# Chunk-parallel recurrent scan with a convergence test and fallback passes: ordering of the Pool squares across passes, side work in the repeated output pass, and the form of the tolerance comparison

A Trainium2 kernel in raw Bass, reviewed for correctness before it was run.

## The reference

~~~python
import numpy as np
import jax
import jax.numpy as jnp
def _softmax(x, axis=-1):
    return jax.nn.softmax(x, axis=axis)
def _gelu(x):
    return jax.nn.gelu(x, approximate=True)
def _silu(x):
    return jax.nn.silu(x)
def _sigmoid(x):
    return jax.nn.sigmoid(x)
def _layernorm(x, axis=-1, eps=1e-05):
    m = jnp.mean(x, axis=axis, keepdims=True)
    v = jnp.var(x, axis=axis, keepdims=True)
    return (x - m) / jnp.sqrt(v + eps)
def _scatter_add(tgt, idx, src, axis=0):
    return tgt.at[idx].add(src)
def _segment_sum(src, seg, n):
    return jax.ops.segment_sum(src, seg, n)
kernel_name = 'mk_prb_d1_jaxref_r8_68d156'
def setup_inputs(seed: int=0):
    np.random.seed(seed)
    _w = jnp.asarray
    def _L0_attn_setup():
        import jax, jax.numpy as jnp
        import numpy as np
        EPS = 1e-06
        def rms(z):
            return z / jnp.sqrt(jnp.mean(z * z, axis=-1, keepdims=True) + EPS)
        def polar_orthogonal(W, iters=12):
            X = W / (jnp.linalg.norm(W) + 1e-08)
            def body(X, _):
                Xn = 1.5 * X - 0.5 * (X @ X.T @ X)
                return (Xn, None)
            X, _ = jax.lax.scan(body, X, None, length=iters)
            return X
        def _reference_tuple_inner(x, Wq, Wv, Wc, identity, W_lh, W_rh):
            B, T, C = x.shape
            O_lh = polar_orthogonal(W_lh)
            O_rh = polar_orthogonal(W_rh)
            q = jnp.einsum('btc,dc->btd', x, Wq)
            v = jnp.einsum('btc,dc->btd', x, Wv)
            def step(h, q_t):
                h_new = rms(h @ O_lh.T + q_t @ O_rh.T)
                return (h_new, h_new)
            h0 = jnp.broadcast_to(identity, (B, C))
            _, qs = jax.lax.scan(step, h0, jnp.swapaxes(q, 0, 1))
            qs = jnp.swapaxes(qs, 0, 1)
            Y = jnp.einsum('btc,dc->btd', qs * v, Wc)
            return (Y, qs)
        key = jax.random.key(seed)
        ks = jax.random.split(key, 8)
        B, T, C = (4, 512, 128)
        s = 1.0 / np.sqrt(C)
        x = jax.random.normal(ks[0], (B, T, C), dtype=jnp.float32)
        Wq = jax.random.normal(ks[1], (C, C), dtype=jnp.float32) * s
        Wv = jax.random.normal(ks[2], (C, C), dtype=jnp.float32) * s
        Wc = jax.random.normal(ks[3], (C, C), dtype=jnp.float32) * s
        identity = jax.random.uniform(ks[4], (C,), dtype=jnp.float32)
        W_lh = jax.random.normal(ks[5], (C, C), dtype=jnp.float32) * s
        W_rh = jax.random.normal(ks[6], (C, C), dtype=jnp.float32) * s
        return {'x': x, 'Wq': Wq, 'Wv': Wv, 'Wc': Wc, 'identity': identity, 'W_lh': W_lh, 'W_rh': W_rh}
    _L0_attn_in = _L0_attn_setup()
    def _L0_ffn_setup():
        import jax, jax.numpy as jnp
        import numpy as np
        INPUT_SIZE = 128
        OUTPUT_SIZE = 128
        key = jax.random.key(seed)
        kx, kt, kp, ktn, kpn = jax.random.split(key, 5)
        x = jax.random.normal(kx, (8, 256, INPUT_SIZE), dtype=jnp.float32)
        theta = jax.random.normal(kt, (INPUT_SIZE, OUTPUT_SIZE), dtype=jnp.float32) * 0.02
        phi = jax.random.normal(kp, (INPUT_SIZE, OUTPUT_SIZE), dtype=jnp.float32) * 0.02
        theta_noise = jax.random.normal(ktn, (INPUT_SIZE, OUTPUT_SIZE), dtype=jnp.float32) * 0.01
        phi_noise = jax.random.normal(kpn, (INPUT_SIZE, OUTPUT_SIZE), dtype=jnp.float32) * 0.01
        return {'x': x, 'theta': theta, 'phi': phi, 'theta_noise': theta_noise, 'phi_noise': phi_noise}
    _L0_ffn_in = _L0_ffn_setup()
    _d = {'L0_attn_x': _L0_attn_in['x'], 'L0_attn_Wq': _L0_attn_in['Wq'], 'L0_attn_Wv': _L0_attn_in['Wv'], 'L0_attn_Wc': _L0_attn_in['Wc'], 'L0_attn_identity': _L0_attn_in['identity'], 'L0_attn_W_lh': _L0_attn_in['W_lh'], 'L0_attn_W_rh': _L0_attn_in['W_rh'], 'L0_ffn_theta': _L0_ffn_in['theta'], 'L0_ffn_phi': _L0_ffn_in['phi'], 'L0_ffn_theta_noise': _L0_ffn_in['theta_noise'], 'L0_ffn_phi_noise': _L0_ffn_in['phi_noise']}
    _x0 = _d['L0_attn_x']
    _d['L0_attn_x'] = jax.random.normal(jax.random.fold_in(jax.random.key(seed), 1), (8, 512, 128), dtype=_x0.dtype)
    del _x0
    return _d
def reference(L0_attn_x, L0_attn_Wq, L0_attn_Wv, L0_attn_Wc, L0_attn_identity, L0_attn_W_lh, L0_attn_W_rh, L0_ffn_theta, L0_ffn_phi, L0_ffn_theta_noise, L0_ffn_phi_noise):
    def _L0_attn_ref(x, Wq, Wv, Wc, identity, W_lh, W_rh):
        import jax, jax.numpy as jnp
        import numpy as np
        EPS = 1e-06
        def rms(z):
            return z / jnp.sqrt(jnp.mean(z * z, axis=-1, keepdims=True) + EPS)
        def polar_orthogonal(W, iters=12):
            X = W / (jnp.linalg.norm(W) + 1e-08)
            def body(X, _):
                Xn = 1.5 * X - 0.5 * (X @ X.T @ X)
                return (Xn, None)
            X, _ = jax.lax.scan(body, X, None, length=iters)
            return X
        def _reference_tuple_inner(x, Wq, Wv, Wc, identity, W_lh, W_rh):
            B, T, C = x.shape
            O_lh = polar_orthogonal(W_lh)
            O_rh = polar_orthogonal(W_rh)
            q = jnp.einsum('btc,dc->btd', x, Wq)
            v = jnp.einsum('btc,dc->btd', x, Wv)
            def step(h, q_t):
                h_new = rms(h @ O_lh.T + q_t @ O_rh.T)
                return (h_new, h_new)
            h0 = jnp.broadcast_to(identity, (B, C))
            _, qs = jax.lax.scan(step, h0, jnp.swapaxes(q, 0, 1))
            qs = jnp.swapaxes(qs, 0, 1)
            Y = jnp.einsum('btc,dc->btd', qs * v, Wc)
            return (Y, qs)
        return _reference_tuple_inner(x, Wq, Wv, Wc, identity, W_lh, W_rh)[0]
    def _L0_ffn_ref(x, theta, phi, theta_noise, phi_noise):
        import jax, jax.numpy as jnp
        import numpy as np
        INPUT_SIZE = 128
        OUTPUT_SIZE = 128
        real = jnp.einsum('bti,io->bto', x, jnp.cos(theta + theta_noise))
        imag = jnp.einsum('bti,io->bto', x, jnp.sin(phi + phi_noise))
        return jnp.sqrt(real * real + imag * imag)
    x = L0_attn_x
    xn = _layernorm(x, axis=-1)
    x = x + _L0_attn_ref(xn, L0_attn_Wq, L0_attn_Wv, L0_attn_Wc, L0_attn_identity, L0_attn_W_lh, L0_attn_W_rh) + _L0_ffn_ref(xn, L0_ffn_theta, L0_ffn_phi, L0_ffn_theta_noise, L0_ffn_phi_noise)
    return x
_drawn_inputs = setup_inputs
def setup_inputs(seed=0):
    import zlib
    import numpy as np
    out = dict(_drawn_inputs(seed))
    spreads = {}
    factors = {'L0_attn_identity': 4.661, 'L0_ffn_theta': 8.0, 'L0_ffn_theta_noise': 8.0}
    for name, (base, spread) in spreads.items():
        noise = np.random.default_rng([zlib.crc32(name.encode()), seed]).standard_normal(out[name].shape)
        drawn = base * np.exp(spread * noise) if base else spread * noise
        out[name] = jnp.asarray(drawn.astype(out[name].dtype))
    for name, factor in factors.items():
        out[name] = (out[name] * factor).astype(out[name].dtype)
    return out
~~~

## The kernel before

This version failed with a data race:

~~~text
RaceCondition: Single-core race (core 0)
WRITE(Q0) without proper synchronization with prior op WRITE(Q0) which is Pool instruction #264, but this WRITE is only synchronized with Pool instructions through #263.
Prior Instruction I-705 :  PL TensorTensor wait:S[r_ready0]>=R[Pool_tmp_702] out=[dt.float32@Q0_set:[[128, 128], [1, 128]]] in=[dt.float32@EDGE_R0_set:[[132, 128], [33, 4], [1, 32]], dt.float32@EDGE_R0_set:[[132, 128], [33, 4], [1, 32]]] op=AluOpType.mult  update:S[q_ready0]++1
Current Instruction I-617 :  PL TensorTensor wait:S[r_ready0]>=R[Pool_tmp_614] out=[dt.float32@Q0_set:[[128, 128], [1, 128]]] in=[dt.float32@RT_set:[[4096, 128], [1, 128]], dt.float32@RT_set:[[4096, 128], [1, 128]]] op=AluOpType.mult  update:S[q_ready0]++1
~~~

~~~python
from contextlib import ExitStack
import math
import concourse.bass as bass
from concourse import mybir
ALU = mybir.AluOpType
ACT = mybir.ActivationFunctionType
F32 = mybir.dt.float32
I32 = mybir.dt.int32
BF16 = mybir.dt.bfloat16
AX = mybir.AxisListType
LN_EPS = 1e-5
RMS_EPS = 1e-6
NORM_EPS = 1e-8
POLAR_ITERS = 12
STEPS = 16
WARM = 4
TOL = 4e-6
FIRST = 4
GUESSES = WARM - 1
TWO_PI_A = 6.28125
TWO_PI_B = 0.0019350051879882812
TWO_PI_C = 2.0 * math.pi - TWO_PI_A - TWO_PI_B
ROUND = 12582912.0
SIN_MAX = 3.1415925
SIN_ITERS = 2
LN_ITER = 1
def bass_layer(nc, x, Wq, Wv, Wc, identity, W_lh, W_rh, theta, phi, theta_noise, phi_noise, out):
    B, T, C = x.shape
    P = C
    NCHUNK = T // STEPS
    GROUPS = B * NCHUNK // P
    GB = B // GROUPS
    TILES = GROUPS * STEPS
    GW = GROUPS * P
    BANK = 512
    BT = BANK // P
    BATCHES = TILES // BT
    XQ = 4
    QS = STEPS // XQ
    FFN_PASSES = 2
    FC = P // FFN_PASSES
    F0 = FIRST * GROUPS
    assert P == 128 and GROUPS == 2 and GB * NCHUNK == P and WARM == FFN_PASSES + 2 and F0 % BT == 0
    DVE_PROJ = [("u", t) for t in range(F0 + BT, TILES)] + [("u", t) for t in range(BT)]
    ACT_PROJ = [("u", t) for t in range(BT, F0)]
    V0 = TILES - F0 - len(ACT_PROJ)
    ACT_PROJ += [("v", t) for t in range(V0)]
    DVE_PROJ += [("v", t) for t in range(V0, TILES)]
    OUT_BATCHES = [(t, BT) for t in range(0, TILES - BT, BT)] + [(t, BT // 2) for t in range(TILES - BT, TILES, BT // 2)]
    BATCH_OF = [(b, t - first, n) for b, (first, n) in enumerate(OUT_BATCHES) for t in range(first, first + n)]
    ctx = ExitStack()
    with ctx:
        def sb(name, shape, dt=F32):
            return ctx.enter_context(nc.sbuf_tensor(name, shape, dt))
        def sem(name):
            return ctx.enter_context(nc.semaphore(name))
        bank = [ctx.enter_context(nc.psum_tensor(f"bank{i}", [P, BANK], F32)) for i in range(8)]
        X = sb("X", [P, GROUPS, STEPS, C])
        XN = sb("XN", [P, GROUPS, STEPS, C])
        XF = sb("XF", [P, GROUPS, STEPS, C])
        OUT = sb("OUT", [P, GROUPS, STEPS, C])
        XNT = sb("XNT", [P, STEPS * GW])
        UT = sb("UT", [P, STEPS * GW])
        VT = sb("VT", [P, STEPS * GW])
        WT = sb("WT", [P, STEPS * GW])
        RT = sb("RT", [P, STEPS * GW])
        EDGE = [sb(f"EDGE{g}", [P, GB, NCHUNK + 1]) for g in range(GROUPS)]
        EDGE_R = [sb(f"EDGE_R{g}", [P, GB, NCHUNK + 1]) for g in range(GROUPS)]
        EDGE_RI = [sb(f"EDGE_RI{g}", [P, GB, NCHUNK + 1]) for g in range(GROUPS)]
        START = [sb(f"START{g}", [P, P]) for g in range(GROUPS)]
        SQ = [sb(f"SQ{g}", [P, P]) for g in range(GROUPS)]
        MIX = [sb(f"MIX{g}", [P, P]) for g in range(GROUPS)]
        Q = [sb(f"Q{g}", [P, P]) for g in range(GROUPS)]
        SQ16 = [sb(f"SQ16_{g}", [P, P], BF16) for g in range(GROUPS)]
        Q16 = [sb(f"Q16_{g}", [P, P], BF16) for g in range(GROUPS)]
        MEAN16 = sb("MEAN16", [P, P], BF16)
        EPS_MEAN16 = sb("EPS_MEAN16", [P, P], BF16)
        ONES16 = sb("ONES16", [P, P], BF16)
        DIFF = [sb(f"DIFF{g}", [P, P]) for g in range(GROUPS)]
        STATS = sb("STATS", [P, TILES, 6])
        MV = sb("MV", [P, TILES, 2])
        SD = sb("SD", [P, TILES])
        RSTD = sb("RSTD", [P, TILES])
        SHIFT = sb("SHIFT", [P, TILES])
        WQ = sb("WQ", [P, P])
        WV = sb("WV", [P, P])
        WC = sb("WC", [P, P])
        WVT = sb("WVT", [P, P])
        WCT = sb("WCT", [P, P])
        MT = sb("MT", [P, P])
        WP = [sb(f"WP{m}", [P, P]) for m in range(2)]
        PX = [sb(f"PX{m}", [P, P]) for m in range(2)]
        PXT = [[sb(f"PXT{m}_{par}", [P, P]) for m in range(2)] for par in range(2)]
        PP = [sb(f"PP{m}", [P, P]) for m in range(2)]
        SSW = sb("SSW", [P, 2])
        NRM = sb("NRM", [P, 2])
        NRE = sb("NRE", [P, 2])
        NRI = sb("NRI", [P, 2])
        H0 = sb("H0", [P, 1])
        IDENT = sb("IDENT", [P, P])
        IDENT15 = sb("IDENT15", [P, P])
        ONES_WIDE = sb("ONES_WIDE", [P, BANK])
        ONES = ONES_WIDE[:, 0:P]
        MEAN = sb("MEAN", [P, P])
        EPS_MEAN = sb("EPS_MEAN", [P, P])
        EPS_LN = sb("EPS_LN", [P, 1])
        ANG = sb("ANG", [P, 2, P])
        NOISE = sb("NOISE", [P, 2, P])
        TURN = sb("TURN", [P, 2, P])
        CS = sb("CS", [P, FFN_PASSES, 2, FC])
        RPACK = [sb(f"RPACK{i}", [P, P]) for i in range(2)]
        FSQ = sb("FSQ", [P, 2, 2 * FC])
        FS = sb("FS", [P, 2, FC])
        FR = sb("FR", [P, 2, FC])
        PV = sb("PV", [P, 2, P])
        RINV = sb("RINV", [P, TILES])
        SAMES = sb("SAMES", [1, P])
        SAME = sb("SAME", [1, 1])
        FLAG = sb("FLAG", [1, 2], I32)
        x_view = x.rearrange("(g b) (k j) c -> g (b k) j c", g=GROUPS, j=STEPS)
        out_view = out.rearrange("(g b) (k j) c -> g (b k) j c", g=GROUPS, j=STEPS)
        names = """wp_loaded w_loaded h0_loaded ang_loaded ones_ready consts_ready ident_ready id15_ready
            polar_ss polar_tot polar_nrm polar_inv polar_nre wp_transposed w_transposed wt_copied
            gram_done pp_done next_done px_copied pxt_copied
            stats_done mv_done sd_done rstd_done shift_done xn_dve xn_act xn_pool xt_done xt_copied mt_done mt_copied
            u_done u_copied v_done v_copied ang_sum turn_a turn_b turn_c turn_d cs_done
            ffn_done ffn_sq ffn_sum ffn_root xf_done h0_placed edge_init start_saved
            pv_done pack_init pack_done rt_done rinv_done y_done out_done
            start_r same_done same_tot same_row flag_ready stored""".split()
        S = {n: sem(n) for n in names}
        x_loaded = [sem(f"x_loaded{q}") for q in range(XQ)]
        w_ready = [sem(f"w_ready{g}") for g in range(GROUPS)]
        y_ready = [sem(f"y_ready{g}") for g in range(GROUPS)]
        m_ready = [sem(f"m_ready{g}") for g in range(GROUPS)]
        sq_ready = [sem(f"sq_ready{g}") for g in range(GROUPS)]
        q_ready = [sem(f"q_ready{g}") for g in range(GROUPS)]
        s_ready = [sem(f"s_ready{g}") for g in range(GROUPS)]
        r_ready = [sem(f"r_ready{g}") for g in range(GROUPS)]
        ri_ready = [sem(f"ri_ready{g}") for g in range(GROUPS)]
        same = [sem(f"same{g}") for g in range(GROUPS)]
        OT = PXT[POLAR_ITERS % 2]
        GRAM, NEXT, NEXTT, PRE = bank[0:2], bank[2:4], bank[4:6], bank[6:8]
        Y, SUM, SIDE, ROW_R = bank[0:2], bank[2:4], bank[4:6], bank[6:8]
        def cols(j, g):
            return slice(j * GW + g * P, j * GW + (g + 1) * P)
        def split(ap):
            return ap.rearrange("p (b k) -> p b k", b=GB)
        def edge_new(buf):
            return buf[:, :, 1:NCHUNK + 1]
        def edge_old(buf):
            return buf[:, :, 0:NCHUNK]
        def r_of(j, g):
            return edge_new(EDGE_R[g]) if j == STEPS - 1 else split(RT[:, cols(j, g)])
        def r_before(j, g):
            return r_of(j - 1, g) if j else edge_old(EDGE_R[g])
        def state(j, g):
            return edge_new(EDGE[g]) if j == STEPS - 1 else split(WT[:, cols(j, g)])
        def guess_start(j, g):
            return split(UT[:, cols(j, g)])
        LAGS = 7
        START_R_AT = (6, 9)
        START_AT = (9, 12)
        OUT_AT = (WARM - 1) * TILES
        def done(p, j):
            return p * STEPS + j - FIRST
        def passes(eng, one_pass):
            for p in range(WARM):
                one_pass(p, F0 if p == 0 else 0, p * TILES, 0)
        def more_passes(eng, one_pass):
            eng.wait_ge(S["flag_ready"], 1)
            more = eng.value_load(FLAG[0:1, 0:1], min_val=0, max_val=1)
            with eng.If(more > 0):
                with eng.Fori(WARM, NCHUNK - 1 + GUESSES) as p:
                    one_pass(p, 0, None, 0)
                one_pass(NCHUNK - 1 + GUESSES, 0, OUT_AT, 1)
            eng.end_ifs()
        def slots(n0, at):
            for n in range(n0, TILES + (LAGS if at == OUT_AT else 0)):
                yield n, *divmod(n, GROUPS)
        def side_slot(at, n):
            return -1 if at is None else at + n
        def guess(at):
            return at is not None and at < OUT_AT
        def q16(at, j):
            return guess(at) and not (at == OUT_AT - TILES and j == STEPS - 1)
        def renewed(at, again):
            return at is None or again
        def low(at):
            return at is not None and at < 2 * TILES
        def ffn_item(slot):
            k = slot - TILES
            return k if 0 <= k < FFN_PASSES * TILES else None
        def out_item(slot, again):
            m = slot - OUT_AT
            return (m, again * TILES + m) if 0 <= m < TILES else (None, None)
        def batch(m, again):
            b, i, n = BATCH_OF[m]
            return again * len(OUT_BATCHES) + b, i, n
        def y_bank(b):
            return (SIDE[0], SIDE[1], ROW_R[1])[b % 3]
        def proj(kind):
            return (MT, UT) if kind == "u" else (WVT, VT)
        block = ctx.enter_context(nc.Block())
        @block.sync
        def _(sp):
            sp.dma_start(WP[0][:, :], W_lh).then_inc(S["wp_loaded"], 16)
            for q in range(XQ):
                for g in range(GROUPS):
                    sp.dma_start(X[:, g, q * QS:(q + 1) * QS, :],
                                 x_view[g, :, q * QS:(q + 1) * QS, :]).then_inc(x_loaded[q], 16)
                if q == 0:
                    for src, dst in ((Wv, WV), (Wc, WC), (Wq, WQ)):
                        sp.dma_start(dst[:, :], src).then_inc(S["w_loaded"], 16)
            def store(t):
                for j in range(QS, STEPS + 1, QS):
                    sp.wait_ge(S["out_done"], t * TILES + j * GROUPS)
                    for g in range(GROUPS):
                        sp.dma_start(out_view[g, :, j - QS:j, :],
                                     OUT[:, g, j - QS:j, :]).then_inc(S["stored"], 16)
                sp.wait_ge(S["stored"], 16 * (t + 1) * XQ * GROUPS)
            store(0)
            sp.wait_ge(S["flag_ready"], 1)
            more = sp.value_load(FLAG[0:1, 0:1], min_val=0, max_val=1)
            with sp.If(more > 0):
                store(1)
            sp.end_ifs()
        @block.gpsimd
        def _(pool):
            pool.memset(IDENT[:, :], 0.0).then_inc(S["ident_ready"], 1)
            pool.wait_ge(S["ident_ready"], 1)
            pool.affine_select(out=IDENT[:, :], in_=IDENT[:, :], compare_op=ALU.not_equal, fill=1.0, base=0,
                               pattern=[[-1, P]], channel_multiplier=1).then_inc(S["ident_ready"], 1)
            for b in range(BATCHES):
                t = b * BT + 3
                j, g = divmod(t, GROUPS)
                pool.wait_ge(S["rstd_done"], b + 1)
                pool.tensor_scalar(XN[:, g, j, :], X[:, g, j, :], MV[:, t, 0:1], RSTD[:, t:t + 1],
                                   ALU.subtract, ALU.mult).then_inc(S["xn_pool"], 1)
            def one_pass(p, n0, at, again):
                if at == OUT_AT:
                    pool.wait_ge(S["v_copied"], len(ACT_PROJ))
                    pool.wait_ge(S["u_copied"], len(DVE_PROJ) + 1)
                for n, j, g in slots(n0, at):
                    if n in START_AT and at == OUT_AT and not again:
                        e = START_AT.index(n)
                        pool.wait_ge(S["start_r"], e + 1)
                        pool.tensor_tensor(split(START[e][:, :]), edge_new(EDGE[e]), edge_new(EDGE_RI[e]),
                                           ALU.mult).then_inc(S["start_saved"], 1)
                    k = ffn_item(side_slot(at, n) - 4)
                    if k is not None:
                        pool.wait_ge(S["ffn_root"], k + 1)
                        h, mj, mg = k // TILES, k % TILES // GROUPS, k % GROUPS
                        pool.tensor_tensor(XF[:, mg, mj, h * FC:(h + 1) * FC], X[:, mg, mj, h * FC:(h + 1) * FC],
                                           FR[:, k % 2, :], ALU.add).then_inc(S["xf_done"], 1)
                    m, k = out_item(side_slot(at, n), again)
                    if m is not None:
                        pool.wait_ge(w_ready[g], done(p, j) + 1)
                        if k >= 2:
                            pool.wait_ge(S["y_done"], k - 1)
                        pool.tensor_tensor(split(PV[:, n % 2, :]), split(VT[:, cols(j, g)]), state(j, g),
                                           ALU.mult).then_inc(S["pv_done"], 1)
                    if n < TILES:
                        pool.wait_ge(r_ready[g], done(p, j) + 1)
                        r = r_of(j, g) if j < STEPS - 1 or at == OUT_AT else edge_old(EDGE_R[g])
                        pool.tensor_tensor(split((Q16 if q16(at, j) else Q)[g][:, :]), r, r,
                                           ALU.mult).then_inc(q_ready[g], 1)
            passes(pool, one_pass)
            more_passes(pool, one_pass)
        @block.scalar
        def _(act):
            act.dma_start(WP[1][:, :], W_rh).then_inc(S["wp_loaded"], 16)
            for src, dst in ((theta, ANG[:, 0, :]), (phi, ANG[:, 1, :]),
                             (theta_noise, NOISE[:, 0, :]), (phi_noise, NOISE[:, 1, :])):
                act.dma_start(dst, src).then_inc(S["ang_loaded"], 16)
            act.dma_start(H0[:, :], identity.rearrange("(c a) -> c a", a=1)).then_inc(S["h0_loaded"], 16)
            act.wait_ge(S["polar_tot"], 1)
            act.activation(NRM[:, :], PRE[0][:, 0:2], ACT.Sqrt).then_inc(S["polar_nrm"], 1)
            act.wait_ge(S["turn_d"], 1)
            for a in range(2):
                act.activation(CS[:, :, a, :], ANG[:, a, :].rearrange("p (h c) -> p h c", h=FFN_PASSES),
                               ACT.Sin).then_inc(S["cs_done"], 1)
            for it in range(SIN_ITERS, POLAR_ITERS + 1):
                if it < POLAR_ITERS - 1:
                    for m in range(2):
                        act.wait_ge(S["next_done"], it * 4 + m + 1)
                        act.copy(PX[m][:, :], NEXT[m][:, 0:P]).then_inc(S["px_copied"], 1)
                b = it - LN_ITER - 1
                if 0 <= b < BATCHES:
                    act.wait_ge(S["mv_done"], (b + 1) * BT)
                    act.activation(SD[:, b * BT:(b + 1) * BT], MV[:, b * BT:(b + 1) * BT, 1:2], ACT.Sqrt,
                                   bias=EPS_LN[:, :]).then_inc(S["sd_done"], 1)
                    t = b * BT + 2
                    j, g = divmod(t, GROUPS)
                    act.wait_ge(S["shift_done"], b + 1)
                    act.activation(XN[:, g, j, :], X[:, g, j, :], ACT.Identity, bias=SHIFT[:, t:t + 1],
                                   scale=RSTD[:, t:t + 1]).then_inc(S["xn_act"], 1)
                b = it - LN_ITER - 2
                if 0 <= b < BATCHES:
                    act.wait_ge(S["xt_done"], b + 1)
                    act.copy(XNT[:, b * BANK:(b + 1) * BANK], PRE[b % 2][:, :]).then_inc(S["xt_copied"], 1)
            def side_work(p, slot, again):
                k = slot - 1 - F0
                if 0 <= k < len(ACT_PROJ):
                    kind, t = ACT_PROJ[k]
                    act.wait_ge(S["v_done"], k + 1)
                    act.copy(proj(kind)[1][:, t * P:(t + 1) * P], SIDE[k % 2][:, 0:P]).then_inc(S["v_copied"], 1)
                k = ffn_item(slot - 1)
                if k is not None:
                    act.wait_ge(S["ffn_done"], k + 1)
                    if k >= 2:
                        act.wait_ge(S["ffn_sum"], k - 1)
                    act.activation(FSQ[:, k % 2, :], SIDE[k % 2][:, 0:2 * FC], ACT.Square).then_inc(S["ffn_sq"], 1)
                k = ffn_item(slot - 3)
                if k is not None:
                    act.wait_ge(S["ffn_sum"], k + 1)
                    if k >= 2:
                        act.wait_ge(S["xf_done"], k - 1)
                    act.activation(FR[:, k % 2, :], FS[:, k % 2, :], ACT.Sqrt).then_inc(S["ffn_root"], 1)
                m, k = out_item(slot - 1, again)
                if m is not None:
                    b, i, _ = batch(m, again)
                    mj, mg = divmod(m, GROUPS)
                    act.wait_ge(r_ready[mg], done(p, mj) + 1)
                    if i == 0 and b >= 2:
                        act.wait_ge(S["rt_done"], b - 1)
                    act.copy(split(RPACK[b % 2][32 * i:32 * i + 1, :]),
                             r_of(mj, mg)[32 * i:32 * i + 1, :, :]).then_inc(S["pack_done"], 1)
            def one_pass(p, n0, at, again):
                for n, j, g in slots(n0, at):
                    if n < TILES:
                        act.wait_ge(w_ready[g], done(p, j) + 1)
                        act.activation(split((SQ16 if low(at) else SQ)[g][:, :]),
                                       guess_start(j, g) if at == 0 and j == FIRST else state(j, g),
                                       ACT.Square).then_inc(sq_ready[g], 1)
                    side_work(p, side_slot(at, n), again)
                    if n < TILES:
                        act.wait_ge(s_ready[g], done(p, j) + 1)
                        act.activation(r_of(j, g), split(SUM[g][:, 0:P]), ACT.Sqrt).then_inc(r_ready[g], 1)
            passes(act, one_pass)
            more_passes(act, one_pass)
        @block.vector
        def _(dve):
            dve.memset(ONES_WIDE[:, :], 1.0).then_inc(S["ones_ready"], 1)
            dve.memset(MEAN[:, :], 1.0 / C).then_inc(S["consts_ready"], 1)
            dve.memset(EPS_MEAN[:, :], RMS_EPS / C).then_inc(S["consts_ready"], 1)
            dve.memset(EPS_LN[:, :], LN_EPS).then_inc(S["consts_ready"], 1)
            dve.memset(MEAN16[:, :], 1.0 / C).then_inc(S["consts_ready"], 1)
            dve.memset(EPS_MEAN16[:, :], RMS_EPS / C).then_inc(S["consts_ready"], 1)
            dve.memset(ONES16[:, :], 1.0).then_inc(S["consts_ready"], 1)
            for g in range(GROUPS):
                dve.memset(EDGE[g][:, :, :], 0.0).then_inc(S["edge_init"], 1)
                dve.memset(EDGE_R[g][:, :, :], 1.0).then_inc(S["edge_init"], 1)
                dve.memset(EDGE_RI[g][:, :, :], 1.0).then_inc(S["edge_init"], 1)
                dve.memset(RPACK[g][:, :], 0.0).then_inc(S["pack_init"], 1)
            dve.wait_ge(S["ident_ready"], 2)
            dve.tensor_scalar(IDENT15[:, :], IDENT[:, :], 1.5, None, ALU.mult).then_inc(S["id15_ready"], 1)
            dve.wait_ge(S["wp_loaded"], 2 * 16)
            for m in range(2):
                dve.tensor_tensor_reduce(out=PP[m][:, :], in0=WP[m][:, :], in1=WP[m][:, :], scale=1.0, scalar=0.0,
                                         op0=ALU.mult, op1=ALU.add,
                                         accum_out=SSW[:, m:m + 1]).then_inc(S["polar_ss"], 1)
            dve.wait_ge(S["polar_nrm"], 1)
            dve.tensor_scalar(NRE[:, :], NRM[:, :], NORM_EPS, None, ALU.add).then_inc(S["polar_nre"], 1)
            dve.wait_ge(S["polar_nre"], 1)
            dve.reciprocal(NRI[:, :], NRE[:, :]).then_inc(S["polar_inv"], 1)
            dve.wait_ge(S["polar_inv"], 1)
            dve.wait_ge(S["wp_transposed"], 1)
            for m in range(2):
                dve.tensor_scalar(PX[m][:, :], WP[m][:, :], NRI[:, m:m + 1], None,
                                  ALU.mult).then_inc(S["px_copied"], 1)
            for m in range(2):
                dve.tensor_scalar(PXT[0][m][:, :], PRE[1][:, m * P:(m + 1) * P], NRI[:, m:m + 1], None,
                                  ALU.mult).then_inc(S["pxt_copied"], 1)
            def angles_sum():
                dve.wait_ge(S["ang_loaded"], 4 * 16)
                dve.tensor_tensor(ANG[:, :, :], ANG[:, :, :], NOISE[:, :, :], ALU.add).then_inc(S["ang_sum"], 1)
                dve.wait_ge(S["ang_sum"], 1)
                dve.tensor_scalar(ANG[:, 0, :], ANG[:, 0, :], math.pi / 2, None, ALU.add).then_inc(S["ang_sum"], 1)
                dve.wait_ge(S["ang_sum"], 2)
                dve.tensor_scalar(TURN[:, :, :], ANG[:, :, :], 0.5 / math.pi, ROUND, ALU.mult,
                                  ALU.add).then_inc(S["turn_a"], 1)
            def angles_turns():
                dve.wait_ge(S["turn_a"], 1)
                dve.tensor_scalar(TURN[:, :, :], TURN[:, :, :], ROUND, None, ALU.subtract).then_inc(S["turn_b"], 1)
                dve.wait_ge(S["turn_b"], 1)
                for n, part in enumerate((TWO_PI_A, TWO_PI_B, TWO_PI_C)):
                    dve.scalar_tensor_tensor(out=ANG[:, :, :], in0=TURN[:, :, :], scalar=-part, in1=ANG[:, :, :],
                                             op0=ALU.mult, op1=ALU.add).then_inc(S["turn_c"], 1)
                    dve.wait_ge(S["turn_c"], n + 1)
                dve.tensor_scalar(ANG[:, :, :], ANG[:, :, :], SIN_MAX, -SIN_MAX, ALU.min,
                                  ALU.max).then_inc(S["turn_d"], 1)
            def place_h0():
                dve.wait_ge(S["h0_loaded"], 16)
                dve.wait_ge(S["edge_init"], 3 * GROUPS)
                for g in range(GROUPS):
                    dve.tensor_scalar(EDGE[g][:, :, 0:1], EDGE[g][:, :, 0:1], H0[:, 0:1], None,
                                      ALU.add).then_inc(S["h0_placed"], 1)
            def weights_transposed():
                dve.wait_ge(S["w_transposed"], 1)
                dve.tensor_copy(WVT[:, :], PRE[1][:, 2 * P:3 * P]).then_inc(S["wt_copied"], 1)
                dve.tensor_copy(WCT[:, :], PRE[1][:, 3 * P:4 * P]).then_inc(S["wt_copied"], 1)
            def row_stats(b, half):
                if 0 <= b < BATCHES:
                    dve.wait_ge(x_loaded[b * BT // GROUPS // QS], 16 * GROUPS)
                    for t in range(b * BT + half * BT // 2, b * BT + (half + 1) * BT // 2):
                        j, g = divmod(t, GROUPS)
                        dve.bn_stats(STATS[:, t, :], X[:, g, j, :]).then_inc(S["stats_done"], 1)
            def row_mean_var(b):
                if 0 <= b < BATCHES:
                    for t in range(b * BT, (b + 1) * BT):
                        dve.wait_ge(S["stats_done"], t + 1)
                        dve.bn_aggr(MV[:, t, :], STATS[:, t, :]).then_inc(S["mv_done"], 1)
            def row_rstd(b):
                if 0 <= b < BATCHES:
                    dve.wait_ge(S["sd_done"], b + 1)
                    dve.reciprocal(RSTD[:, b * BT:(b + 1) * BT],
                                   SD[:, b * BT:(b + 1) * BT]).then_inc(S["rstd_done"], 1)
                    dve.wait_ge(S["rstd_done"], b + 1)
                    t = b * BT + 2
                    dve.scalar_tensor_tensor(out=SHIFT[:, t:t + 1], in0=MV[:, t, 0:1], scalar=-1.0,
                                             in1=RSTD[:, t:t + 1], op0=ALU.mult,
                                             op1=ALU.mult).then_inc(S["shift_done"], 1)
                    for t in range(b * BT, b * BT + 2):
                        j, g = divmod(t, GROUPS)
                        dve.tensor_scalar(XN[:, g, j, :], X[:, g, j, :], MV[:, t, 0:1], RSTD[:, t:t + 1],
                                          ALU.subtract, ALU.mult).then_inc(S["xn_dve"], 1)
            dve.wait_ge(S["id15_ready"], 1)
            for it in range(POLAR_ITERS):
                for m in range(2):
                    dve.wait_ge(S["gram_done"], it * 2 + m + 1)
                    dve.scalar_tensor_tensor(out=PP[m][:, :], in0=GRAM[m][:, 0:P], scalar=-0.5,
                                             in1=IDENT15[:, :], op0=ALU.mult, op1=ALU.add).then_inc(S["pp_done"], 1)
                if it == 0:
                    angles_sum()
                if it == 1:
                    weights_transposed()
                row_mean_var(it - LN_ITER - 1)
                row_stats(it - LN_ITER, 0)
                for m in range(2):
                    if it < SIN_ITERS:
                        dve.wait_ge(S["next_done"], it * 4 + m + 1)
                        dve.tensor_copy(PX[m][:, :], NEXT[m][:, 0:P]).then_inc(S["px_copied"], 1)
                    last = it == POLAR_ITERS - 1
                    dve.wait_ge(S["next_done"], it * 4 + (m + 1 if last else m + 3))
                    dve.tensor_copy(PXT[(it + 1) % 2][m][:, :], NEXTT[m][:, 0:P]).then_inc(S["pxt_copied"], 1)
                if it == 0:
                    angles_turns()
                if it == 1:
                    place_h0()
                row_rstd(it - LN_ITER - 1)
                row_stats(it - LN_ITER, 1)
            dve.wait_ge(S["mt_done"], 1)
            dve.tensor_copy(MT[:, :], GRAM[0][:, 0:P]).then_inc(S["mt_copied"], 1)
            dve.wait_ge(S["u_done"], 1)
            for g in range(GROUPS):
                dve.tensor_copy(UT[:, cols(FIRST, g)], ROW_R[0][:, g * P:(g + 1) * P]).then_inc(w_ready[g], 1)
            dve.tensor_copy(UT[:, (F0 + GROUPS) * P:(F0 + BT) * P],
                            ROW_R[0][:, GROUPS * P:BT * P]).then_inc(S["u_copied"], 1)
            def edge_inverse(p, g, done_sem):
                dve.wait_ge(r_ready[g], done(p, 0))
                dve.reciprocal(edge_new(EDGE_RI[g]), edge_new(EDGE_R[g])).then_inc(done_sem, 1)
            def check_stage(p, g, stage):
                if stage == 0:
                    dve.wait_ge(r_ready[g], done(p, STEPS))
                    dve.wait_ge(S["start_saved"], g + 1)
                    dve.tensor_tensor(split(DIFF[g][:, :]), split(START[g][:, :]), edge_new(EDGE_R[g]),
                                      ALU.mult).then_inc(same[g], 1)
                if stage == 1:
                    dve.wait_ge(same[g], 1)
                    dve.wait_ge(w_ready[g], done(p, STEPS))
                    dve.tensor_tensor(split(DIFF[g][:, :]), edge_new(EDGE[g]), split(DIFF[g][:, :]),
                                      ALU.subtract).then_inc(same[g], 1)
                if stage == 2:
                    dve.wait_ge(same[g], 2)
                    dve.scalar_tensor_tensor(out=DIFF[g][:, :], in0=DIFF[g][:, :], scalar=1.0 / (TOL * TOL),
                                             in1=DIFF[g][:, :], op0=ALU.mult, op1=ALU.mult).then_inc(same[g], 1)
                if stage == 3:
                    dve.wait_ge(same[g], 3)
                    dve.wait_ge(q_ready[g], done(p, STEPS))
                    dve.tensor_tensor(DIFF[g][:, :], DIFF[g][:, :], Q[g][:, :], ALU.is_le).then_inc(S["same_done"], 1)
            def side_work(slot, again):
                k = slot - 2 - F0
                if 0 <= k < len(DVE_PROJ):
                    kind, t = DVE_PROJ[k]
                    dve.wait_ge(S["u_done"], k + 2)
                    dve.tensor_copy(proj(kind)[1][:, t * P:(t + 1) * P],
                                    ROW_R[(k + 1) % 2][:, 0:P]).then_inc(S["u_copied"], 1)
                k = ffn_item(slot - 3)
                if k is not None:
                    dve.wait_ge(S["ffn_sq"], k + 1)
                    if k >= 2:
                        dve.wait_ge(S["ffn_root"], k - 1)
                    dve.tensor_tensor(FS[:, k % 2, :], FSQ[:, k % 2, 0:FC], FSQ[:, k % 2, FC:2 * FC],
                                      ALU.add).then_inc(S["ffn_sum"], 1)
                m = slot - 5 - OUT_AT
                if 0 <= m < TILES + LAGS and slot >= OUT_AT:
                    for b, (first, size) in enumerate(OUT_BATCHES):
                        count = again * len(OUT_BATCHES) + b
                        t = m - size + 1
                        if first <= t < first + size:
                            tj, tg = divmod(t, GROUPS)
                            if t == first:
                                dve.wait_ge(S["rinv_done"], count + 1)
                                dve.wait_ge(S["y_done"], again * TILES + first + size)
                            dve.scalar_tensor_tensor(out=OUT[:, tg, tj, :],
                                                     in0=y_bank(count)[:, (t - first) * P:(t - first + 1) * P],
                                                     scalar=RINV[:, t:t + 1], in1=XF[:, tg, tj, :],
                                                     op0=ALU.mult, op1=ALU.add).then_inc(S["out_done"], 1)
                m, _ = out_item(slot - 4, again)
                if m is not None:
                    count, i, size = batch(m, again)
                    if i == size - 1:
                        dve.wait_ge(S["rt_done"], count + 1)
                        dve.reciprocal(RINV[:, m + 1 - size:m + 1], ROW_R[0][:, 0:size]).then_inc(S["rinv_done"], 1)
            def u_ready(p, m):
                for pipe, copied, before in ((DVE_PROJ, "u_copied", 1), (ACT_PROJ, "v_copied", 0)):
                    if ("u", m) in pipe:
                        if (m >= F0) == (p == 0):
                            dve.wait_ge(S[copied], pipe.index(("u", m)) + 1 + before)
                        return
                dve.wait_ge(S["u_copied"], 1)
            def one_pass(p, n0, at, again):
                for n, j, g in slots(n0, at):
                    if at == OUT_AT and not again:
                        if n in START_R_AT:
                            edge_inverse(p, START_R_AT.index(n), S["start_r"])
                        for e in range(GROUPS):
                            check_stage(p, e, n - TILES - 1 - e)
                    i = done(p, j)
                    if at in (0, TILES) and n < TILES:
                        u_ready(p, n)
                    if n >= TILES or (at == 0 and j == FIRST):
                        side_work(side_slot(at, n), again)
                    elif j == 0 and renewed(at, again):
                        edge_inverse(p, g, ri_ready[g])
                        dve.wait_ge(ri_ready[g], p - (WARM - 1))
                        dve.wait_ge(y_ready[g], i)
                        dve.tensor_tensor(split(MIX[g][:, :]), split(Y[g][:, 0:P]), edge_old(EDGE_RI[g]),
                                          ALU.mult).then_inc(m_ready[g], 1)
                        side_work(side_slot(at, n), again)
                        dve.wait_ge(m_ready[g], i)
                        dve.tensor_tensor(WT[:, cols(j, g)], MIX[g][:, :], UT[:, cols(j, g)],
                                          ALU.add).then_inc(w_ready[g], 1)
                    else:
                        dve.wait_ge(r_ready[g], i)
                        dve.tensor_tensor(split(MIX[g][:, :]), split(UT[:, cols(j, g)]), r_before(j, g),
                                          ALU.mult).then_inc(m_ready[g], 1)
                        side_work(side_slot(at, n), again)
                        dve.wait_ge(y_ready[g], i)
                        dve.wait_ge(m_ready[g], i)
                        if j == STEPS - 1 and at == OUT_AT and not again:
                            dve.wait_ge(S["start_saved"], GROUPS)
                        dve.tensor_tensor(state(j, g), split(MIX[g][:, :]), split(Y[g][:, 0:P]),
                                          ALU.add).then_inc(w_ready[g], 1)
            passes(dve, one_pass)
            dve.wait_ge(S["same_tot"], 1)
            dve.tensor_scalar(SAMES[:, :], SUM[1][0:1, 0:P], GROUPS * P - 0.5, None, ALU.is_ge, ALU.add,
                              accum_out=SAME[:, :]).then_inc(S["same_row"], 1)
            dve.wait_ge(S["same_row"], 1)
            dve.tensor_scalar(FLAG[:, 0:1], SAME[:, :], P - 0.5, None, ALU.is_lt).then_inc(S["flag_ready"], 1)
            dve.wait_ge(S["stored"], 16 * XQ * GROUPS)
            more_passes(dve, one_pass)
        @block.tensor
        def _(pe):
            def keep_warm(n):
                for _ in range(n):
                    pe.matmul(bank[0][:, :], ONES_WIDE[:, 0:P], ONES_WIDE[:, :], start=True, stop=True)
            pe.wait_ge(S["ones_ready"], 1)
            keep_warm(3)
            pe.wait_ge(S["polar_ss"], 2)
            pe.matmul(PRE[0][:, 0:2], ONES[:, :], SSW[:, :], start=True, stop=True).then_inc(S["polar_tot"], 1)
            pe.wait_ge(S["ident_ready"], 2)
            for m in range(2):
                last = pe.transpose(PRE[1][:, m * P:(m + 1) * P], WP[m][:, :], IDENT[:, :])
            last.then_inc(S["wp_transposed"], 1)
            keep_warm(1)
            def transpose_tiles(b, half):
                if not 0 <= b < BATCHES:
                    return
                if b < 2:
                    pe.wait_ge(S["polar_nrm"], 1)
                    pe.wait_ge(S["wt_copied"], 2)
                else:
                    pe.wait_ge(S["xt_copied"], b - 1)
                for k in range(half * BT // 2, (half + 1) * BT // 2):
                    j, g = divmod(b * BT + k, GROUPS)
                    pe.wait_ge(*((S["xn_dve"], 2 * b + k + 1), (S["xn_dve"], 2 * b + k + 1),
                                 (S["xn_act"], b + 1), (S["xn_pool"], b + 1))[k])
                    last = pe.transpose(PRE[b % 2][:, k * P:(k + 1) * P], XN[:, g, j, :], IDENT[:, :])
                if half:
                    last.then_inc(S["xt_done"], 1)
            for it in range(POLAR_ITERS):
                for m in range(2):
                    pe.wait_ge(S["px_copied"], it * 2 + m + 1)
                    pe.matmul(GRAM[m][:, 0:P], PX[m][:, :], PX[m][:, :], start=True,
                              stop=True).then_inc(S["gram_done"], 1)
                if it == 1:
                    pe.wait_ge(S["w_loaded"], 3 * 16)
                    pe.wait_ge(S["pxt_copied"], 2)
                    for i, w in enumerate((WV, WC)):
                        last = pe.transpose(PRE[1][:, (2 + i) * P:(3 + i) * P], w[:, :], IDENT[:, :])
                    last.then_inc(S["w_transposed"], 1)
                transpose_tiles(it - LN_ITER - 2, 0)
                for m in range(2):
                    pe.wait_ge(S["pxt_copied"], it * 2 + m + 1)
                    pe.wait_ge(S["pp_done"], it * 2 + m + 1)
                    if it < POLAR_ITERS - 1:
                        pe.matmul(NEXT[m][:, 0:P], PXT[it % 2][m][:, :], PP[m][:, :], start=True,
                                  stop=True).then_inc(S["next_done"], 1)
                for m in range(2):
                    pe.matmul(NEXTT[m][:, 0:P], PP[m][:, :], PXT[it % 2][m][:, :], start=True,
                              stop=True).then_inc(S["next_done"], 1)
                transpose_tiles(it - LN_ITER - 2, 1)
            pe.wait_ge(S["pxt_copied"], POLAR_ITERS * 2 + 2)
            pe.matmul(GRAM[0][:, 0:P], WQ[:, :], OT[1][:, :], start=True, stop=True).then_inc(S["mt_done"], 1)
            for b in range(POLAR_ITERS - LN_ITER - 2, BATCHES):
                transpose_tiles(b, 0)
                transpose_tiles(b, 1)
            pe.wait_ge(S["mt_copied"], 1)
            pe.wait_ge(S["xt_copied"], BATCHES)
            pe.matmul(ROW_R[0][:, :], MT[:, :], XNT[:, F0 * P:F0 * P + BANK], start=True, stop=True).then_inc(S["u_done"], 1)
            pe.wait_ge(S["cs_done"], 2)
            pe.wait_ge(S["h0_placed"], GROUPS)
            def side_work(p, slot, again):
                k = slot - F0
                if 0 <= k < len(ACT_PROJ):
                    kind, t = ACT_PROJ[k]
                    if k >= 2:
                        pe.wait_ge(S["v_copied"], k - 1)
                    pe.matmul(SIDE[k % 2][:, 0:P], proj(kind)[0][:, :], XNT[:, t * P:(t + 1) * P],
                              start=True, stop=True).then_inc(S["v_done"], 1)
                if 0 <= k < len(DVE_PROJ):
                    kind, t = DVE_PROJ[k]
                    if k >= 1:
                        pe.wait_ge(S["u_copied"], k)
                    pe.matmul(ROW_R[(k + 1) % 2][:, 0:P], proj(kind)[0][:, :], XNT[:, t * P:(t + 1) * P],
                              start=True, stop=True).then_inc(S["u_done"], 1)
                k = ffn_item(slot)
                if k is not None:
                    h, m = divmod(k, TILES)
                    if k == 0:
                        pe.wait_ge(S["v_copied"], len(ACT_PROJ))
                    if k >= 2:
                        pe.wait_ge(S["ffn_sq"], k - 1)
                    pe.matmul(SIDE[k % 2][:, 0:2 * FC].rearrange("r (a c) -> r a c", a=2),
                              XNT[:, m * P:(m + 1) * P], CS[:, h, :, :],
                              start=True, stop=True).then_inc(S["ffn_done"], 1)
                m, k = out_item(slot - 1, again)
                if m is not None:
                    b, i, _ = batch(m, again)
                    if k == 0:
                        pe.wait_ge(S["ffn_sq"], FFN_PASSES * TILES)
                        pe.wait_ge(S["u_copied"], len(DVE_PROJ) + 1)
                    if i == 0 and b >= 3:
                        first, size = OUT_BATCHES[(b - 3) % len(OUT_BATCHES)]
                        pe.wait_ge(S["out_done"], (b - 3) // len(OUT_BATCHES) * TILES + first + size)
                    pe.wait_ge(S["pv_done"], k + 1)
                    pe.matmul(y_bank(b)[:, i * P:(i + 1) * P], PV[:, m % 2, :], WCT[:, :],
                              start=True, stop=True).then_inc(S["y_done"], 1)
                m, k = out_item(slot - 2, again)
                if m is not None:
                    b, i, size = batch(m, again)
                    if i == size - 1:
                        pe.wait_ge(S["pack_init"], 2)
                        pe.wait_ge(S["pack_done"], k + 1)
                        if b:
                            pe.wait_ge(S["rinv_done"], b)
                        pe.matmul(ROW_R[0][:, 0:size], RPACK[b % 2][:, :], IDENT[:, 0:32 * size:32],
                                  start=True, stop=True).then_inc(S["rt_done"], 1)
            def one_pass(p, n0, at, again):
                for n, j, g in slots(n0, at):
                    if n < TILES:
                        pe.wait_ge(w_ready[g], done(p, j) + 1)
                        start = at == 0 and j == FIRST
                        w = guess_start(j, g) if start else edge_old(EDGE[g]) if j == STEPS - 1 else state(j, g)
                        pe.matmul(split(Y[g][:, 0:P]), OT[0][:, :], w, start=True,
                                  stop=True).then_inc(y_ready[g], 1)
                        ones = start or (j == 0 and renewed(at, again))
                        if not ones:
                            pe.wait_ge(q_ready[g], done(p, j))
                        if guess(at):
                            q, eps_mean = ONES16[:, :] if ones else Q16[g][:, :], EPS_MEAN16
                        else:
                            q, eps_mean = ONES if ones else Q[g][:, :], EPS_MEAN
                        sq, mean = (SQ16[g], MEAN16) if low(at) else (SQ[g], MEAN)
                        pe.matmul(SUM[g][:, 0:P], eps_mean[:, :], q, start=True, stop=False)
                        pe.wait_ge(sq_ready[g], done(p, j) + 1)
                        pe.matmul(SUM[g][:, 0:P], mean[:, :], sq[:, :], start=False,
                                  stop=True).then_inc(s_ready[g], 1)
                    side_work(p, side_slot(at, n), again)
            passes(pe, one_pass)
            pe.wait_ge(S["same_done"], GROUPS)
            pe.matmul(SUM[1][:, 0:P], ONES[:, :], DIFF[0][:, :], start=True, stop=False)
            pe.matmul(SUM[1][:, 0:P], ONES[:, :], DIFF[1][:, :], start=False, stop=True).then_inc(S["same_tot"], 1)
            more_passes(pe, one_pass)
_INS = ['L0_attn_x', 'L0_attn_Wq', 'L0_attn_Wv', 'L0_attn_Wc', 'L0_attn_identity', 'L0_attn_W_lh', 'L0_attn_W_rh',
        'L0_ffn_theta', 'L0_ffn_phi', 'L0_ffn_theta_noise', 'L0_ffn_phi_noise']
_OUTS = [((8, 512, 128), 'float32')]
def kernel(**inputs):
    import numpy as _np
    import concourse.bacc as _bacc
    from concourse import mybir as _mybir
    from concourse.bass_utils import run_bass_kernel_spmd as _run
    nc = _bacc.Bacc("TRN2", target_bir_lowering=False, num_devices=1)
    arrays, args = {}, []
    for name in _INS:
        a = _np.ascontiguousarray(inputs[name])
        arrays[f"in_{name}_dram"] = a
        args.append(nc.dram_tensor(f"in_{name}_dram", a.shape, _mybir.dt.from_np(a.dtype), kind="ExternalInput").ap())
    for i, (shape, dtype) in enumerate(_OUTS):
        dt = _mybir.dt.from_np(_np.dtype(dtype))
        args.append(nc.dram_tensor(f"out_{i}_dram", shape, dt, kind="ExternalOutput").ap())
    bass_layer(nc, *args)
    r = _run(nc, [arrays], core_ids=[0])
    return r.results[0]["out_0_dram"]
~~~

## The change

The kernel runs the 512-step normalised recurrence as 32 chunks of 16 steps in parallel: four warm passes, then a device-side test of whether chunk ends have stopped moving. If the test fails, a device loop and one final output pass make the scan exact. This revision makes TensorE wait for the Pool square of the previous step at every step but the very first, so consecutive writes of `Q` are ordered even where a renewed pass reads `ONES` instead. It also keeps FFN side work out of the repeated output pass, and states the tolerance test as `Q*TOL² >= DIFF²` rather than dividing by `TOL²`.

~~~diff
--- before.py
+++ after.py
@@ -186,11 +186,11 @@
         def renewed(at, again):
             return at is None or again
         def low(at):
             return at is not None and at < 2 * TILES
-        def ffn_item(slot):
+        def ffn_item(slot, again):
             k = slot - TILES
-            return k if 0 <= k < FFN_PASSES * TILES else None
+            return k if 0 <= k < FFN_PASSES * TILES and not again else None
         def out_item(slot, again):
             m = slot - OUT_AT
             return (m, again * TILES + m) if 0 <= m < TILES else (None, None)
         def batch(m, again):
@@ -245,9 +245,9 @@
                         e = START_AT.index(n)
                         pool.wait_ge(S["start_r"], e + 1)
                         pool.tensor_tensor(split(START[e][:, :]), edge_new(EDGE[e]), edge_new(EDGE_RI[e]),
                                            ALU.mult).then_inc(S["start_saved"], 1)
-                    k = ffn_item(side_slot(at, n) - 4)
+                    k = ffn_item(side_slot(at, n) - 4, again)
                     if k is not None:
                         pool.wait_ge(S["ffn_root"], k + 1)
                         h, mj, mg = k // TILES, k % TILES // GROUPS, k % GROUPS
                         pool.tensor_tensor(XF[:, mg, mj, h * FC:(h + 1) * FC], X[:, mg, mj, h * FC:(h + 1) * FC],
@@ -303,15 +303,15 @@
                 if 0 <= k < len(ACT_PROJ):
                     kind, t = ACT_PROJ[k]
                     act.wait_ge(S["v_done"], k + 1)
                     act.copy(proj(kind)[1][:, t * P:(t + 1) * P], SIDE[k % 2][:, 0:P]).then_inc(S["v_copied"], 1)
-                k = ffn_item(slot - 1)
+                k = ffn_item(slot - 1, again)
                 if k is not None:
                     act.wait_ge(S["ffn_done"], k + 1)
                     if k >= 2:
                         act.wait_ge(S["ffn_sum"], k - 1)
                     act.activation(FSQ[:, k % 2, :], SIDE[k % 2][:, 0:2 * FC], ACT.Square).then_inc(S["ffn_sq"], 1)
-                k = ffn_item(slot - 3)
+                k = ffn_item(slot - 3, again)
                 if k is not None:
                     act.wait_ge(S["ffn_sum"], k + 1)
                     if k >= 2:
                         act.wait_ge(S["xf_done"], k - 1)
@@ -471,22 +471,22 @@
                     dve.tensor_tensor(split(DIFF[g][:, :]), edge_new(EDGE[g]), split(DIFF[g][:, :]),
                                       ALU.subtract).then_inc(same[g], 1)
                 if stage == 2:
                     dve.wait_ge(same[g], 2)
-                    dve.scalar_tensor_tensor(out=DIFF[g][:, :], in0=DIFF[g][:, :], scalar=1.0 / (TOL * TOL),
-                                             in1=DIFF[g][:, :], op0=ALU.mult, op1=ALU.mult).then_inc(same[g], 1)
+                    dve.tensor_tensor(DIFF[g][:, :], DIFF[g][:, :], DIFF[g][:, :], ALU.mult).then_inc(same[g], 1)
                 if stage == 3:
                     dve.wait_ge(same[g], 3)
                     dve.wait_ge(q_ready[g], done(p, STEPS))
-                    dve.tensor_tensor(DIFF[g][:, :], DIFF[g][:, :], Q[g][:, :], ALU.is_le).then_inc(S["same_done"], 1)
+                    dve.scalar_tensor_tensor(out=DIFF[g][:, :], in0=Q[g][:, :], scalar=TOL * TOL, in1=DIFF[g][:, :],
+                                             op0=ALU.mult, op1=ALU.is_ge).then_inc(S["same_done"], 1)
             def side_work(slot, again):
                 k = slot - 2 - F0
                 if 0 <= k < len(DVE_PROJ):
                     kind, t = DVE_PROJ[k]
                     dve.wait_ge(S["u_done"], k + 2)
                     dve.tensor_copy(proj(kind)[1][:, t * P:(t + 1) * P],
                                     ROW_R[(k + 1) % 2][:, 0:P]).then_inc(S["u_copied"], 1)
-                k = ffn_item(slot - 3)
+                k = ffn_item(slot - 3, again)
                 if k is not None:
                     dve.wait_ge(S["ffn_sq"], k + 1)
                     if k >= 2:
                         dve.wait_ge(S["ffn_root"], k - 1)
@@ -634,9 +634,9 @@
                     if k >= 1:
                         pe.wait_ge(S["u_copied"], k)
                     pe.matmul(ROW_R[(k + 1) % 2][:, 0:P], proj(kind)[0][:, :], XNT[:, t * P:(t + 1) * P],
                               start=True, stop=True).then_inc(S["u_done"], 1)
-                k = ffn_item(slot)
+                k = ffn_item(slot, again)
                 if k is not None:
                     h, m = divmod(k, TILES)
                     if k == 0:
                         pe.wait_ge(S["v_copied"], len(ACT_PROJ))
@@ -675,9 +675,9 @@
                         w = guess_start(j, g) if start else edge_old(EDGE[g]) if j == STEPS - 1 else state(j, g)
                         pe.matmul(split(Y[g][:, 0:P]), OT[0][:, :], w, start=True,
                                   stop=True).then_inc(y_ready[g], 1)
                         ones = start or (j == 0 and renewed(at, again))
-                        if not ones:
+                        if not start:
                             pe.wait_ge(q_ready[g], done(p, j))
                         if guess(at):
                             q, eps_mean = ONES16[:, :] if ones else Q16[g][:, :], EPS_MEAN16
                         else:
~~~

## The check

The check is the build for the chip, then a run in the instruction-level simulator with its race detector on. The run must end, and the outputs must be finite and agree with the reference within bounds. The ways it can end:

A. it passes
B. a data race: two accesses to the same memory (SBUF, PSUM or DRAM) that nothing orders, a PSUM bank conflict among them
C. a semaphore race: a wait that different increments can meet, or an increment or clear that is not ordered with a wait and can change what the wait sees
D. deadlock or hang: instructions wait on each other for ever, whether the build finds the cycle, the simulator stops, or the run times out
E. NaN or inf turns up in an output or on the way
F. wrong values: finite, but they differ from the reference by more than the check allows
G. a read of memory that was never written or still holds another tile's data, or an access out of bounds
H. the build refuses the kernel: no space, an operand or instruction that the hardware rules do not allow, or a check of the builder such as low-precision accumulation
I. the chip stops the program with an error

## The review, before the run

**The reported race.** Pool writes `Q[g]` at (p,15). Step (p+1,0) of a renewed pass reads `ONES`, so the old TensorE code never waited there and nothing ordered the next Pool write of `Q[g]`.

Now `if not start: pe.wait_ge(q_ready[g], done(p, j))` runs at j=0 too. The chain is q_ready → PE → `s_ready` → ACT sqrt → `r_ready` → Pool, separately for each g.

Counts: pass 0 gives 12 squares per g and passes 1–3 give 48, so 60. At p=4, j=0 the wait is 4·16−4 = 60. At p=34 it is 540 = 12+33·16. The wait is met by an earlier Pool square that depends only on earlier PE work, so no cycle forms.

**Other buffers in the device loop.**
- `SUM[g]`: PE rewrites after `w_ready`. DVE has by then waited `r_ready >= done(p,j)`, through `edge_inverse` at j=0. Safe.
- `Y[g]`: consumed by `MIX` (j=0) or `state` (j≥1) before `w_ready`. Safe.
- `SQ[g]`: the next ACT write follows w_ready ← r_ready ← s_ready. Safe.
- `EDGE_RI`: DVE waits `ri_ready >= p-(WARM-1)`, which is 1 at p=4 and 31 at p=34, after 1 and 31 increments. The Pool read for `START` is closed by `start_saved` in pass 3.
- `EDGE`, `EDGE_R`: the readers at (p,15) are covered by `y_ready`, `sq_ready` and `q_ready` before the writes at (p+1,15).
- `Q` read by check stage 3: `same_done` → PE → pass-4 s_ready → Pool. Safe.

**Repeated output pass (p=34, again=1).** This deserves the least trust, because the earlier race stopped the run before reaching it.
- Without the guard, ACT slot 96 would redo FFN item 63 from a `SIDE` bank that by then holds output products. All five `ffn_item` calls now pass `again`. At again=0 the condition is unchanged, and in the loop the slot is −1.
- Projection indices start at 88 on TensorE, 87 on ScalarE and 86 on VectorE, past both lists (24 and 36 entries).
- Output batches: 9 per pass and three rotating banks, so batch 9 uses `SIDE[0]` like batch 6. Its wait `out_done >= 28` alone is loose, since tile 28 is emitted before tile 27. However, DVE finished all 32 before the pass began, and PE inherits that through w_ready.
- `RPACK[1]` for batch 9 waits `rt_done >= 8`, so batch 7 is finished. `ROW_R[0]` waits `rinv_done >= 9`.
- `PV[0]` at k=32 waits `y_done >= 31`, which covers its last reader.
- `OUT` is rewritten after `stored >= 128`. The second DRAM store follows SP's own wait for 128, then out_done 40, 48, 56 and 64.

PSUM groups keep to whole separate banks (Y 0–1, SUM 2–3, SIDE 4–5, ROW_R 6–7).

**Tolerance test.** `scalar_tensor_tensor` gives (Q·TOL²) ≥ DIFF², the same predicate as before. The DIFF chain is ordered by `same[g]` 1, 2, 3, and `Q` by `q_ready`. R grows about √2 per step over 60 steps, to about 1e9. Q is then about 1e18 and Q·1.6e−11 about 1.6e7, so neither overflow nor underflow occurs.

**Values.** The polar step X(1.5I − 0.5XᵀX), transposes, `MT`, `WCT` and the shifted edges match the reference. Renewal divides by the old R and uses eps·1, which is right. Column 0 stays H0 with R=1. Passes 4–34 are 31, and chunk 0 is already right, so chunk 31 is exact at the end. If the flag stays 0, contraction of about 2⁻⁸ per pass leaves errors near 1e−6.

**Build.** The new wait uses a register expression already used elsewhere in the loop. `is_ge` as second op with fp32 SBUF operands in one quadrant looks legal.

Chances: A 0.83, B 0.06, C 0.02, D 0.02, E 0.01, F 0.04, G 0.005, H 0.01, I 0.005.

Forecast: A

## The result

The version passed the check.

## Why

**Consecutive writes of `Q[g]`.** The earlier message decides this place. It names two Pool `TensorTensor` writes of `Q0`, both with a register-held wait on `r_ready0`. One reads `EDGE_R0`, which is the j=15 square. The other reads `RT`, which fits the j=0 square of the next trip.

In the loop, j=0 takes `ONES`, and the old line `if not ones:` made TensorE skip its wait there. Before the next write of `Q0`, nothing waited on the j=15 square of group 0. "Only synchronized … through #263" fits: the square issued just before it, (14, group 1), was covered by TensorE's wait at (15, group 1).

Now `if not start: pe.wait_ge(q_ready[g], done(p, j))` runs at j=0 too. The chain is Pool's square, TensorE, `s_ready`, ScalarE's Sqrt, `r_ready`, Pool's next square. The passing run shows no such race.

**Counts.** Pass 0 makes 12 squares per group and passes 1 to 3 make 48. At p=4, j=0 the wait is 64−4 = 60, exactly that total. At p=34 it is 540 = 12+33·16. Each awaited square lies earlier in Pool's code and needs only earlier TensorE work, so no cycle forms. One more in the wait value would have asked for the square that itself waits for this TensorE step.

**The repeated output pass.** It runs with `at` = 96 and `again` = 1, so the FFN tail offsets fall back into range. Without `and not again`:
- Pool at slots 96 to 99 would rewrite `XF` for items 60 to 63, that is columns 64–127 of tiles 28 to 31. Its `ffn_root` waits are already met.
- `FR[0]` then no longer holds item 60, since item 62 overwrote it.
- ScalarE at slot 96 would square `SIDE[1]`, which last held output products of batch 7.

Stale semaphore totals would order none of this, so a race or wrong `XF` would follow. This is reasoning from the code; that variant alone was not run. The new guard reaches all five call sites. Inside the loop the slot is −1, which never matched.

**Banks and `OUT` in the repeat.** Batch 9 reuses `SIDE[0]` after batch 6. Its wait `out_done >= 28` is loose, because tiles are finished in the order 26, 28, 27, 29. VectorE, however, waits for `S["stored"]` at 128 before any further pass, which needs all 32 tiles. Every engine's p=4 work then follows from VectorE's `w_ready`. The same wait protects `OUT` while the first store reads it.

**The comparison.** `in0=Q`, `op0=mult` by `TOL * TOL`, `op1=is_ge` against DIFF² is the old predicate with the factor moved across. Swapping `in0` and `in1` would have scaled the wrong side. With R estimated near 1e9, Q·TOL² is about 1.6e7, well inside fp32.

**What the evidence does not settle.** Which way `FLAG` went in the passing run is not printed. As the code reads, register-held waits come only from the `Fori` loop, so the earlier run took the fallback. The predicate differs only in rounding, so the same input probably did so again. Whether the guard or the rewritten comparison was needed for the pass is not shown, since all the edits came together.

## On a chip

The convergence flag leans on ScalarE's Sqrt: the Trainium skill's ScalarE page ("Activation LUTs") gives a measured worst error of 58 ULP on [1,2), about 7e-6, against `TOL = 4e-6`. Nothing shown says how closely the simulator models that table, and the run time of 31 additional passes on a chip is not shown either.

## The review in hindsight

The forecast was right. The step that decided it was following `q_ready` through TensorE, `s_ready`, ScalarE and `r_ready` back to Pool, and checking the wait values 60 and 540 against the actual number of squares. Testing the loose `out_done >= 28` and closing it with the wait on `stored` also mattered.

There is a modest flaw in the treatment of the flag. "If the flag stays 0, contraction of about 2⁻⁸ per pass leaves errors near 1e−6" is an estimate. The printed race message carries register-held waits, which only the `Fori` loop makes, so the test had set the flag in that run. The review used this only indirectly, when it said that the race stopped the run before the repeat, and did not say that the fallback, to which that sentence does not apply, was then the likely branch.

Of the damage that the guard prevents, it described only ScalarE's item 63. Pool's rewriting of `XF` for items 60 to 63 is what would have reached the output.

## What to carry to other kernels

When one branch of a pass stops reading a buffer, check what then orders the next write of it: the reader's wait may have been the only link, even between two writes by the same engine. When a block of work is emitted a second time, list every pipelined side task whose slot offset falls back into range, because semaphore totals from the first time may satisfy its waits at once. A wait on a total proves no more than the order in which the increments can land, which for DMAs need not be the order of issue, so write that order out with numbers.
